# A change to a kernel

A Trainium2 kernel in raw Bass. Each change is traced through the code before it is run; then its result is given, and at the end why.

## The inputs

From the reference program:

~~~python
kernel_name = 'mk_gnn_preln_d1_gnn_r8_38d407'
_drawn_inputs = setup_inputs
def setup_inputs(seed: int=0):
    np.random.seed(seed)
    _w = jnp.asarray
    def _rec_inputs():
        import jax
        import jax.numpy as jnp
        _gk = jax.random.key(seed)
        x = -0.0001006 + 1 * jax.random.normal(jax.random.fold_in(_gk, 1), (6250, 96), jnp.float32)
        _s = jax.random.randint(jax.random.fold_in(_gk, 2), (50000,), 0, 6250, jnp.int32)
        _d = jax.random.randint(jax.random.fold_in(_gk, 3), (50000,), 0, 6250, jnp.int32)
        _loop = jnp.arange(6250, dtype=jnp.int32)
        src = jnp.concatenate([_s, _d, _loop])
        dst = jnp.concatenate([_d, _s, _loop])
        _o = jnp.argsort(dst, stable=True)
        src = src[_o]
        dst = dst[_o]
        edge_attr_96 = 5.93493e-05 + 1.00006 * jax.random.normal(jax.random.fold_in(_gk, 11), (106250, 96), jnp.float32)
        return (x, src, dst, edge_attr_96)
    x, src, dst, edge_attr_96 = _rec_inputs()
    def _L0_gnn_setup():
        import jax, jax.numpy as jnp
        import numpy as np
        N_NODES = 6250
        N_EDGES = 100000
        NIN = 96
        NOUT = 96
        key = jax.random.key(seed)
        ks = jax.random.split(key, 10)
        s = 1.0 / np.sqrt(NIN)
        so = 1.0 / np.sqrt(NOUT)
        return {'x': jax.random.normal(ks[0], (N_NODES, NIN), dtype=jnp.float32), 'edge_index': jax.random.randint(ks[1], (2, N_EDGES), 0, N_NODES, dtype=jnp.int64), 'edge_attr': jax.random.normal(ks[2], (N_EDGES, NIN), dtype=jnp.float32), 'W_edge': jax.random.uniform(ks[3], (NIN, NIN), jnp.float32, -s, s), 'b_edge': jax.random.uniform(ks[4], (NIN,), jnp.float32, -s, s), 'eps': jnp.zeros((), dtype=jnp.float32), 'W1': jax.random.uniform(ks[5], (NOUT, NIN), jnp.float32, -s, s), 'b1': jax.random.uniform(ks[6], (NOUT,), jnp.float32, -s, s), 'W2': jax.random.uniform(ks[7], (NOUT, NOUT), jnp.float32, -so, so), 'b2': jax.random.uniform(ks[8], (NOUT,), jnp.float32, -so, so)}
    _L0_gnn_all = _L0_gnn_setup()
    _L0_gnn_in = {k: v for k, v in _L0_gnn_all.items() if k in ('W_edge', 'b_edge', 'eps', 'W1', 'b1', 'W2', 'b2')}
    del _L0_gnn_all
    return {'x': x, 'src': src, 'dst': dst, 'edge_attr_96': edge_attr_96, 'L0_gnn_W_edge': _L0_gnn_in['W_edge'], 'L0_gnn_b_edge': _L0_gnn_in['b_edge'], 'L0_gnn_eps': _L0_gnn_in['eps'], 'L0_gnn_W1': _L0_gnn_in['W1'], 'L0_gnn_b1': _L0_gnn_in['b1'], 'L0_gnn_W2': _L0_gnn_in['W2'], 'L0_gnn_b2': _L0_gnn_in['b2']}
def setup_inputs(seed=0):
    import zlib
    import numpy as np
    out = dict(_drawn_inputs(seed))
    spreads = {}
    factors = {'L0_gnn_b1': 6.168}
    for name, (base, spread) in spreads.items():
        noise = np.random.default_rng([zlib.crc32(name.encode()), seed]).standard_normal(out[name].shape)
        drawn = base * np.exp(spread * noise) if base else spread * noise
        out[name] = jnp.asarray(drawn.astype(out[name].dtype))
    for name, factor in factors.items():
        out[name] = (out[name] * factor).astype(out[name].dtype)
    return out
~~~

## The kernel

This version passes the check below. Lines that stand in the diff are not repeated here, as marked.

~~~python
from contextlib import ExitStack
import numpy as np
import concourse.bass as bass
from concourse import mybir
ALU = mybir.AluOpType
# ... lines 6 to 11 stand in the diff
HALF_TILES = 5
WINDOW = 128
# ... lines 14 to 20 stand in the diff
NODE_RUN = 5
# ... lines 22 to 50 stand in the diff
                       if i < len(halves[k])) for i in range(len(halves[g]))] for g in range(GROUPS)]
# ... lines 52 to 60 stand in the diff
        def sb(name, shape, dt=F32):
            return ctx.enter_context(nc.sbuf_tensor(name, shape, dt))
        def psum(name, shape, dt=F32):
            return ctx.enter_context(nc.psum_tensor(name, shape, dt))
        def sem(name):
            return ctx.enter_context(nc.semaphore(name))
        x_all = sb("x_all", [NP, COLS * D])
        h_all = sb("h_all", [NP, COLS * D])
        stats = sb("stats", [NP, COLS, 6])
        raw_stats = sb("raw_stats", [128, GROUP_TILES, 6])
        mean2 = sb("mean2", [128, COLS + GROUP_TILES])
        gap = sb("gap", [128, COLS + GROUP_TILES])
        spread2 = sb("spread2", [128, COLS + GROUP_TILES])
        std = sb("std", [128, COLS + GROUP_TILES])
        rstd = sb("rstd", [128, COLS + GROUP_TILES])
# ... lines 76 to 82 stand in the diff
        w1 = sb("w1", [D, D])
        b1_col = sb("b1_col", [D, 1])
        w2 = sb("w2", [D + 1, WINDOW])
        ident = sb("ident", [128, 128])
        iota_sb = sb("iota_sb", [128, WINDOW])
        dst_by_row = sb("dst_by_row", [BOUND_ROWS, dst_rows.shape[1]], I32)
        first_last = sb("first_last", [BOUND_ROWS, 2])
        bounds_f = sb("bounds_f", [128, 2 * BOUND_ROWS])
        bounds_i = sb("bounds_i", [1, 2 * BOUND_ROWS], I32)
        src_all = sb("src_all", [128, TILES + 1], I32)
        dst_all = sb("dst_all", [128, TILES + 1], I32)
# ... lines 94 to 111 stand in the diff
        dst_in = sem("dst_in")
        dst_rows_in = sem("dst_rows_in")
        weights_in = sem("weights_in")
        ident_made = sem("ident_made")
        iota_made = sem("iota_made")
        iota_copied = sem("iota_copied")
        ones_set = sem("ones_set")
        hidden_ones_set = sem("hidden_ones_set")
        dve_step = sem("dve_step")
        var_ready = sem("var_ready")
        std_done = sem("std_done")
        norm_ready = sem("norm_ready")
        h_done = sem("h_done")
        table_stored = sem("table_stored")
        raw_var_ready = sem("raw_var_ready")
        raw_std_done = sem("raw_std_done")
        raw_norm_ready = sem("raw_norm_ready")
        raw_h_done = sem("raw_h_done")
        bounds_min_max = sem("bounds_min_max")
        bounds_spread = sem("bounds_spread")
        bounds_ready = sem("bounds_ready")
        one_eps_set = sem("one_eps_set")
        h_turned = sem("h_turned")
        h_turned_copied = sem("h_turned_copied")
# ... lines 136 to 141 stand in the diff
        tail_gather_in = sem("tail_gather_in")
        tail_edge_done = sem("tail_edge_done")
        tail_added = sem("tail_added")
        tail_relu_done = sem("tail_relu_done")
        edge_done = sem("edge_done")
        added = sem("added")
        relu_done = sem("relu_done")
        select_made = sem("select_made")
        agg_done = sem("agg_done")
        agg_copied = sem("agg_copied")
        fold_done = sem("fold_done")
        acc_summed = sem("acc_summed")
        offsets_made = sem("offsets_made")
        acc_final = sem("acc_final")
        mlp_relu_done = sem("mlp_relu_done")
        mlp2_done = sem("mlp2_done")
        result_done = sem("result_done")
        stored = sem("stored")
        x_dram = x.rearrange("(p j) d -> p (j d)", p=NP)
# ... lines 161 to 175 stand in the diff
        def _(sp):
            sp.dma_start(src_all[:, 0:first_tiles], src_tiles[:, 0:first_tiles]).then_inc(src_first_in, 16)
            for c in range(LN_CHUNKS):
# ... lines 179 to 200 stand in the diff
                    sp.dma_start(out_dram[a:b, c, :], x_blocks[a:b, c, :]).then_inc(stored, 16)
            sp.wait_ge(stored, 16 * BLOCKS * len(spread))
        @block.gpsimd
        def _(pool):
            nc.gpsimd.memset(ident[:], 0.0).then_inc(ident_made, 1)
            pool.wait_ge(ident_made, 1)
# ... lines 207 to 212 stand in the diff
                tile = first_tile[g] + t
                nc.gpsimd.indirect_dma_start(
                    out=gathered[slot][:, t * D:(t + 1) * D], out_offset=None, in_=table,
                    in_offset=bass.IndirectOffsetOnAxis(ap=src_all[:, tile:tile + 1], axis=0),
                ).then_inc(gather_in[slot][half], 16)
            pool.wait_ge(src_first_in, 16)
            for g in range(RAW_GROUPS):
                for t in range(GROUP_TILES):
                    gather(x, g, t)
            pool.wait_ge(src_rest_in, 16)
            pool.wait_ge(table_stored, 16 * len(spread) * LN_CHUNKS)
            nc.gpsimd.indirect_dma_start(
                out=tail_gathered[:], out_offset=None, in_=h_table,
                in_offset=bass.IndirectOffsetOnAxis(ap=src_all[0:TAIL, TILES:TILES + 1], axis=0),
            ).then_inc(tail_gather_in, 16)
            for g in range(RAW_GROUPS, GROUPS):
                if g >= GATHER_RING:
                    pool.wait_ge(added, adds_to[g - GATHER_RING + 1])
                for t in range(sizes[g]):
                    gather(h_table, g, t)
        @block.scalar
        def _(act):
            act.dma_start(w_edge[0:D, :], w_edge_t).then_inc(weights_in, 16)
            act.dma_start(w_edge[D:D + 1, :], b_edge.rearrange("(a d) -> a d", a=1)).then_inc(weights_in, 16)
            act.dma_start(scale_eps[:], eps.rearrange("(a b) -> a b", a=1).broadcast_to((D, 1))).then_inc(weights_in, 16)
            act.dma_start(w1[:], w1_t).then_inc(weights_in, 16)
            act.dma_start(b1_col[:], b1.rearrange("(d a) -> d a", a=1)).then_inc(weights_in, 16)
            act.dma_start(w2[0:D, 0:D], w2_t).then_inc(weights_in, 16)
            act.dma_start(w2[D:D + 1, 0:D], b2.rearrange("(a d) -> a d", a=1)).then_inc(weights_in, 16)
# ... lines 242 to 248 stand in the diff
                nc.scalar.activation(std[0:NP, cols], spread2[0:NP, cols], ACT.Sqrt, bias=eps_col[0:NP, :],
                                     scale=1.0 / D).then_inc(std_done, 1)
                act.wait_ge(norm_ready, c + 1)
                for col in range(c * LN_COLS, (c + 1) * LN_COLS):
                    at = slice(col * D, (col + 1) * D)
                    last = nc.scalar.activation(h_all[:, at], x_all[:, at], ACT.Relu,
                                                bias=shift[0:NP, col:col + 1], scale=rstd[0:NP, col:col + 1])
                last.then_inc(h_done, 1)
# ... lines 257 to 265 stand in the diff
            base = COLS
            for g in range(GROUPS):
                if g < RAW_GROUPS:
                    act.wait_ge(raw_var_ready, g + 1)
                    nc.scalar.activation(std[:, base:base + GROUP_TILES], spread2[:, base:base + GROUP_TILES], ACT.Sqrt,
                                         bias=eps_col[:], scale=1.0 / D).then_inc(raw_std_done, 1)
                    act.wait_ge(raw_norm_ready, g + 1)
                    for t in range(GROUP_TILES):
                        tile = gathered[g][:, t * D:(t + 1) * D]
                        last = nc.scalar.activation(tile, tile, ACT.Relu, bias=shift[:, base + t:base + t + 1],
                                                    scale=rstd[:, base + t:base + t + 1])
# ... lines 277 to 283 stand in the diff
                    nc.scalar.activation(msg_tail[:], msg_tail[:], ACT.Relu).then_inc(tail_relu_done, 1)
                if BASE_FROM <= g < BASE_FROM + BASES:
                    if g == BASE_FROM:
                        act.wait_ge(one_eps_set, 1)
                    turned_copy(g - BASE_FROM)
            act.wait_ge(acc_final, 1)
            act.wait_ge(hidden_ones_set, 1)
            for c in range(BLOCKS):
                cols = slice(c * BLOCK, (c + 1) * BLOCK)
                nc.scalar.activation(hidden[0:D, cols], acc[:, cols], ACT.Relu,
                                     bias=b1_col[:, 0:1]).then_inc(mlp_relu_done, 1)
        @block.tensor
        def _(pe):
            def edge_features(g):
                pe.wait_ge(edges_in[g % EDGE_RING], 16 * (g // EDGE_RING + 1))
                for t in range(sizes[g]):
                    at = (t % HALF_TILES) * D
                    mm = pe.matmul(edge_ps[g % 2][t // HALF_TILES][:, at:at + D],
# ... lines 302 to 307 stand in the diff
            edge_features(1)
            pe.wait_ge(tail_in, 16)
            pe.wait_ge(iota_copied, 1)
            pe.matmul(tail_ps[0:TAIL, :], edge_tail_in[:], w_edge[:], start=True, stop=True).then_inc(tail_edge_done, 1)
# ... lines 312 to 318 stand in the diff
            pe.wait_ge(bounds_ready, 2)
            window = pe.alloc_register("pe_window")
            pe.reg_mov(window, 1)
            def sum_windows(g, tiles, first, last):
# ... lines 323 to 362 stand in the diff
                    make_base(g - BASE_FROM)
            for c in range(BLOCKS):
                pe.wait_ge(mlp_relu_done, c + 1)
                if c >= 4:
                    pe.wait_ge(result_done, c - 3)
                for i in range(RUN):
                    mm = pe.matmul(edge_ps[c % 2][c // 2 % 2][0:NP, i * D:i * D + WINDOW], hidden_nodes[:, c, i, :],
                                   w2[:], start=True, stop=True)
                mm.then_inc(mlp2_done, 1)
        @block.vector
        def _(dve):
            steps = [0]
            def ordered(instruction):
                steps[0] += 1
                instruction.then_inc(dve_step, 1)
                dve.wait_ge(dve_step, steps[0])
            nc.vector.memset(eps_col[:], LN_EPS)
            nc.vector.memset(w2[:, D:WINDOW], 0.0)
            for b in range(EDGE_RING):
                nc.vector.memset(edge_in[b][D:D + 1, :], 1.0)
            nc.vector.memset(edge_tail_in[D:D + 1, :], 1.0).then_inc(ones_set, 1)
            def combine(of, at, count, parts):
                cols = slice(at, at + count)
                nc.vector.tensor_tensor(gap[0:parts, cols], of[:, :, 1], of[:, :, 4], ALU.subtract)
                nc.vector.tensor_tensor(spread2[0:parts, cols], of[:, :, 2], of[:, :, 5], ALU.add)
                ordered(nc.vector.tensor_tensor(mean2[0:parts, cols], of[:, :, 1], of[:, :, 4], ALU.add))
                ordered(nc.vector.tensor_tensor(gap[0:parts, cols], gap[0:parts, cols], gap[0:parts, cols], ALU.mult))
                return nc.vector.scalar_tensor_tensor(spread2[0:parts, cols], gap[0:parts, cols], D / 4.0,
                                                      spread2[0:parts, cols], ALU.mult, ALU.add)
            def scale_and_shift(at, count, parts):
                cols = slice(at, at + count)
                ordered(nc.vector.reciprocal(rstd[0:parts, cols], std[0:parts, cols]))
                return nc.vector.scalar_tensor_tensor(shift[0:parts, cols], mean2[0:parts, cols], -0.5,
                                                      rstd[0:parts, cols], ALU.mult, ALU.mult)
            for c in range(LN_CHUNKS):
                dve.wait_ge(x_in[c], 16 * len(spread))
                for col in range(c * LN_COLS, (c + 1) * LN_COLS):
                    last = nc.vector.bn_stats(stats[:, col, :], x_all[:, col * D:(col + 1) * D])
                ordered(last)
                combine(stats[:, c * LN_COLS:(c + 1) * LN_COLS, :], c * LN_COLS, LN_COLS, NP).then_inc(var_ready, 1)
                if c >= 1:
                    dve.wait_ge(std_done, c)
                    scale_and_shift((c - 1) * LN_COLS, LN_COLS, NP).then_inc(norm_ready, 1)
            dve.wait_ge(std_done, LN_CHUNKS)
            scale_and_shift((LN_CHUNKS - 1) * LN_COLS, LN_COLS, NP).then_inc(norm_ready, 1)
            nc.vector.memset(acc[:], 0.0).then_inc(acc_summed, 1)
            dve.wait_ge(dst_rows_in, 16)
            nc.vector.tensor_reduce(first_last[:, 0:1], dst_by_row[:], AX.X, ALU.min).then_inc(bounds_min_max, 1)
            nc.vector.tensor_reduce(first_last[:, 1:2], dst_by_row[:], AX.X, ALU.max).then_inc(bounds_min_max, 1)
# ... lines 412 to 459 stand in the diff
                first = dve.value_load(bounds_i[0:1, g:g + 1], min_val=0, max_val=N - 1)
                last_dst = dve.value_load(bounds_i[0:1, BOUND_ROWS + g:BOUND_ROWS + g + 1], min_val=0, max_val=N - 1)
                if g < RAW_GROUPS:
                    if g >= 1:
                        dve.wait_ge(raw_h_done, g)
                    for t in range(GROUP_TILES):
                        dve.wait_ge(gather_in[slot][t // HALF_TILES], 16 * gathers_to[g][t // HALF_TILES])
                        last = nc.vector.bn_stats(raw_stats[:, t, :], gathered[slot][:, t * D:(t + 1) * D])
                    ordered(last)
                    combine(raw_stats[:], base_col, GROUP_TILES, 128).then_inc(raw_var_ready, 1)
# ... lines 470 to 475 stand in the diff
                    nc.vector.tensor_tensor(msg[g % 2][:, t0 * D:t1 * D], edge_ps[g % 2][i][:, 0:(t1 - t0) * D],
                                            gathered[slot][:, t0 * D:t1 * D], ALU.add).then_inc(added, 1)
                if g == RAW_GROUPS:
                    dve.wait_ge(tail_edge_done, 1)
# ... lines 480 to 489 stand in the diff
            nc.vector.memset(eps_col[:], 0.0).then_inc(acc_final, 1)
            dve.wait_ge(x_again_in, 16 * len(spread))
            for c in range(BLOCKS):
                dve.wait_ge(mlp2_done, c + 1)
                nc.vector.tensor_tensor(x_blocks[:, c, :], x_blocks[:, c, :], edge_ps[c % 2][c // 2 % 2][0:NP, 0:RUN * D],
                                        ALU.add).then_inc(result_done, 1)
def kernel(x, src, dst, edge_attr_96, L0_gnn_W_edge, L0_gnn_b_edge, L0_gnn_eps, L0_gnn_W1, L0_gnn_b1, L0_gnn_W2,
           L0_gnn_b2):
    import concourse.bacc as bacc
# ... lines 499 to 517 stand in the diff
        "b_edge": np.asarray(L0_gnn_b_edge),
        "eps": np.asarray(L0_gnn_eps).reshape(1),
        "w1_t": np.asarray(L0_gnn_W1).T,
        "b1": np.asarray(L0_gnn_b1),
        "w2_t": np.asarray(L0_gnn_W2).T,
        "b2": np.asarray(L0_gnn_b2),
    }
    nc = bacc.Bacc("TRN2", target_bir_lowering=False, num_devices=1)
    arrays, args = {}, {}
    for name, a in laid_out.items():
        a = np.ascontiguousarray(a)
        arrays[f"{name}_dram"] = a
        args[name] = nc.dram_tensor(f"{name}_dram", a.shape, mybir.dt.from_np(a.dtype), kind="ExternalInput").ap()
    out = nc.dram_tensor("out_dram", x.shape, F32, kind="ExternalOutput").ap()
    gnn_layer(nc, out=out, **args)
    result = run_bass_kernel_spmd(nc, [arrays], core_ids=[0])
    return result.results[0]["out_dram"]
~~~

## The check

Each version is built for the chip and then run in the instruction-level simulator with its race detector on. The run must end, and the outputs must be finite and agree with the reference within bounds. A version can fail by a data race, a semaphore race, a deadlock, NaN or inf, wrong values, a read of memory that it has not written, or a refusal by the build. The simulator fills memory that was never written with NaN and refuses most reads of bytes that still belong to an earlier tile.

## Change 1, to the kernel above

~~~diff
--- before.py
+++ after.py
@@ -6,6 +6,7 @@
 ACT = mybir.ActivationFunctionType
 F32 = mybir.dt.float32
 I32 = mybir.dt.int32
+BF16 = mybir.dt.bfloat16
 AX = mybir.AxisListType
 EDGE_TILE = 128
 GROUP_TILES = 10
@@ -14,7 +15,11 @@
 BANK = 512
 LN_EPS = 1e-5
 RAW_GROUPS = 3
-LAST_TILES = 5
+LAST_TILES = 6
+PE_FROM = 7
+PE_AHEAD = 2
+SRC_CHUNK = 17
+SPLITS = 3
 GATHER_RING = 5
 EDGE_RING = 3
 NODE_PARTS = 125
@@ -22,29 +27,35 @@
 LN_COLS = 10
 BASE_COLS = 4
 BASE_FROM = 2
-BOUND_ROWS = 96
+BOUND_ROWS = 80
 def engine_spread(parts):
     whole = parts - parts % 16
     return [(0, whole)] + ([(whole, parts)] if whole < parts else [])
 def group_sizes(tiles):
-    ends = 2 * LAST_TILES
-    whole = (tiles - ends) // GROUP_TILES
-    return [GROUP_TILES] * whole + [LAST_TILES] * ((tiles - whole * GROUP_TILES) // LAST_TILES)
-def gnn_layer(nc, x, edge_t, src_tiles, dst_tiles, dst_rows, w_edge_t, b_edge,
+    rest = tiles - 2 * LAST_TILES - PE_FROM * GROUP_TILES
+    paired = rest // (GROUP_TILES + 1)
+    assert paired * (GROUP_TILES + 1) == rest
+    return [(GROUP_TILES, 0)] * PE_FROM + [(GROUP_TILES, 1)] * paired + [(LAST_TILES, 0)] * 2
+def gnn_layer(nc, x, edge_t, src_tiles, pe_src, dst_tiles, dst_rows, w_edge_t, b_edge,
               eps, w1_t, b1, w2_t, b2, out):
     N, D = x.shape
     E = edge_t.shape[1]
     TILES, TAIL = E // EDGE_TILE, E % EDGE_TILE
-    sizes = group_sizes(TILES)
+    pairs = group_sizes(TILES)
+    sizes = [by_pool for by_pool, _ in pairs]
+    tiles_of = [by_pool + by_pe for by_pool, by_pe in pairs]
+    pe_index = [sum(by_pe for _, by_pe in pairs[:g]) if pairs[g][1] else None for g in range(len(pairs))]
+    PE_TILES = sum(by_pe for _, by_pe in pairs)
     GROUPS = len(sizes)
     LAST = GROUPS - 1
-    GE = GROUP_TILES * EDGE_TILE
+    MOST = max(tiles_of)
+    GE = MOST * EDGE_TILE
     NP, RUN = NODE_PARTS, NODE_RUN
     BLOCK = NP * RUN
     BLOCKS = N // BLOCK
     COLS = N // NP
     HALF = HALF_TILES * D
-    first_tile = [sum(sizes[:g]) for g in range(GROUPS)]
+    first_tile = [sum(tiles_of[:g]) for g in range(GROUPS)]
     halves = [[(t, min(t + HALF_TILES, n)) for t in range(0, n, HALF_TILES)] for n in sizes]
     adds_to = [sum(len(h) for h in halves[:g]) for g in range(GROUPS + 1)]
     gathers_to = [[sum(halves[k][i][1] - halves[k][i][0] for k in range(g % GATHER_RING, g + 1, GATHER_RING)
@@ -52,9 +63,12 @@
     base_steps = [(j, min(j + BASE_COLS, COLS)) for j in range(0, COLS, BASE_COLS)]
     BASES = len(base_steps)
     LN_CHUNKS = COLS // LN_COLS
-    assert sum(sizes) == TILES and N == BLOCKS * BLOCK and COLS % LN_COLS == 0 and GROUPS <= BOUND_ROWS
+    SRC_CHUNKS = PE_TILES // SRC_CHUNK
+    HS = SPLITS * D
+    SRCS = SRC_CHUNK * EDGE_TILE
+    assert sum(tiles_of) == TILES and PE_TILES % SRC_CHUNK == 0 and PE_FROM >= LN_CHUNKS + 1 and N == BLOCKS * BLOCK and COLS % LN_COLS == 0 and GROUPS <= BOUND_ROWS
     assert 0 < TAIL and HALF <= BANK and D + WINDOW // 4 == WINDOW and (RUN - 1) * D + WINDOW <= BANK
-    assert BASE_FROM + BASES < GROUPS and BASE_COLS * NP <= BANK
+    assert BASE_FROM + BASES < GROUPS and BASE_COLS * NP <= BANK and 2 * SRCS <= COLS * D
     spread = engine_spread(NP)
     h_table = nc.dram_tensor("h_table", (N, D), F32, kind="Internal").ap()
     with ExitStack() as ctx:
@@ -76,7 +90,11 @@
         shift = sb("shift", [128, COLS + GROUP_TILES])
         eps_col = sb("eps_col", [128, 1])
         acc = sb("acc", [D, N + WINDOW])
-        h_turned_sb = [sb(f"h_turned_sb{b}", [D, BASE_COLS * NP]) for b in range(2)]
+        h_turned_sb = sb("h_turned_sb", [D, BASE_COLS * NP])
+        hs_or_hidden = sb("hs_or_hidden", [128, COLS * HS // 2])
+        left_over = sb("left_over", [NP, LN_COLS * D])
+        onehot = [sb(f"onehot{b}", [NP, COLS, EDGE_TILE], BF16) for b in range(2)]
+        first_node = sb("first_node", [128, 1])
         scale_eps = sb("scale_eps", [D, 1])
         scale_one_eps = sb("scale_one_eps", [D, 1])
         w_edge = sb("w_edge", [D + 1, D])
@@ -94,18 +112,17 @@
         dst_rel = sb("dst_rel", [128, TILES + 1])
         edge_in = [sb(f"edge_in{b}", [D + 1, GE]) for b in range(EDGE_RING)]
         gathered = [sb(f"gathered{b}", [128, GROUP_TILES * D]) for b in range(GATHER_RING)]
-        msg = [sb(f"msg{b}", [128, GROUP_TILES * D]) for b in range(2)]
-        select = sb("select", [128, GROUP_TILES + 1, WINDOW])
+        msg = [sb(f"msg{b}", [128, MOST * D]) for b in range(2)]
+        select = sb("select", [128, MOST, WINDOW])
         agg_sb = sb("agg_sb", [D, WINDOW])
         edge_tail_in = sb("edge_tail_in", [D + 1, TAIL])
         tail_gathered = sb("tail_gathered", [TAIL, D])
         msg_tail = sb("msg_tail", [TAIL, D])
-        hidden = sb("hidden", [D + 1, N])
         edge_ps = [[psum(f"edge_ps{b}{i}", [128, BANK]) for i in range(2)] for b in range(2)]
-        agg_ps = psum("agg_ps", [128, BANK])
-        z_ps = psum("z_ps", [128, BANK])
-        iota_ps = psum("iota_ps", [128, BANK])
-        work_ps = psum("work_ps", [128, BANK])
+        pe_ps = psum("pe_ps", [128, BANK])
+        iota_bank = psum("iota_bank", [128, BANK])
+        sums_ps = psum("sums_ps", [128, BANK])
+        base_ps = psum("base_ps", [128, BANK])
         src_first_in = sem("src_first_in")
         src_rest_in = sem("src_rest_in")
         x_in = [sem(f"x_in{c}") for c in range(LN_CHUNKS)]
@@ -136,6 +153,12 @@
         base_made = sem("base_made")
         base_added = sem("base_added")
         x_again_in = sem("x_again_in")
+        split_step = sem("split_step")
+        hs_made = sem("hs_made")
+        pe_src_in = sem("pe_src_in")
+        node_made = sem("node_made")
+        onehot_made = sem("onehot_made")
+        pe_gathered = sem("pe_gathered")
         edges_in = [sem(f"edges_in{b}") for b in range(EDGE_RING)]
         gather_in = [[sem(f"gather_in{b}{i}") for i in range(2)] for b in range(GATHER_RING)]
         tail_in = sem("tail_in")
@@ -161,15 +184,23 @@
         table_dram = h_table.rearrange("(p j) d -> p (j d)", p=NP)
         x_by_block = x.rearrange("(w p i) d -> p w (i d)", p=NP, i=RUN)
         out_dram = out.rearrange("(w p i) d -> p w (i d)", p=NP, i=RUN)
-        x_blocks = x_all[:].rearrange("p (w c) -> p w c", w=BLOCKS)
+        agg_ps = sums_ps[:, 0:WINDOW]
+        z_ps = sums_ps[:, WINDOW:2 * WINDOW]
+        tail_ps = pe_ps[:, 0:D]
+        bounds_ps = base_ps[:, 0:2 * BOUND_ROWS]
+        iota_ps = iota_bank[:, 0:WINDOW]
+        x_blocks = h_all[:].rearrange("p (w c) -> p w c", w=BLOCKS)
+        src_row = x_all[:, 0:SRCS].bitcast(I32)
+        node_of = x_all[:, SRCS:2 * SRCS].bitcast(BF16)
+        hs = hs_or_hidden[0:NP, :].bitcast(BF16).rearrange("p (j c) -> p j c", c=HS)
+        hidden = hs_or_hidden[0:D + 1, 0:N]
         acc_nodes = acc[:, 0:N].rearrange("f (p j) -> f j p", p=NP)
-        hidden_nodes = hidden[:].rearrange("f (w p i) -> f w i p", p=NP, i=RUN)
-        tail_ps = iota_ps[:, WINDOW:WINDOW + D]
+        hidden_nodes = hidden.rearrange("f (w p i) -> f w i p", p=NP, i=RUN)
         first_tiles = RAW_GROUPS * GROUP_TILES
         def chunk_of(c):
             return slice(c * LN_COLS * D, (c + 1) * LN_COLS * D)
         def edges_of(g):
-            return edge_t[:, first_tile[g] * EDGE_TILE:(first_tile[g] + sizes[g]) * EDGE_TILE]
+            return edge_t[:, first_tile[g] * EDGE_TILE:(first_tile[g] + tiles_of[g]) * EDGE_TILE]
         N_WEIGHTS = 7
         block = ctx.enter_context(nc.Block())
         @block.sync
@@ -179,22 +210,32 @@
                 for a, b in spread:
                     sp.dma_start(x_all[a:b, chunk_of(c)], x_dram[a:b, chunk_of(c)]).then_inc(x_in[c], 16)
             sp.dma_start(dst_all[:], dst_tiles).then_inc(dst_in, 16)
-            sp.dma_start(edge_in[0][0:D, :], edges_of(0)).then_inc(edges_in[0], 16)
+            sp.dma_start(edge_in[0][0:D, 0:GROUP_TILES * EDGE_TILE], edges_of(0)).then_inc(edges_in[0], 16)
             sp.dma_start(src_all[:, first_tiles:TILES + 1], src_tiles[:, first_tiles:TILES + 1]).then_inc(src_rest_in, 16)
             for g in range(1, EDGE_RING):
-                sp.dma_start(edge_in[g][0:D, :], edges_of(g)).then_inc(edges_in[g], 16)
+                sp.dma_start(edge_in[g][0:D, 0:GROUP_TILES * EDGE_TILE], edges_of(g)).then_inc(edges_in[g], 16)
             for c in range(LN_CHUNKS):
                 sp.wait_ge(h_done, c + 1)
                 for a, b in spread:
                     sp.dma_start(table_dram[a:b, chunk_of(c)], h_all[a:b, chunk_of(c)]).then_inc(table_stored, 16)
+            def load_pe_src(c):
+                for a, b in spread:
+                    sp.dma_start(src_row[a:b, :], pe_src[c:c + 1, :].broadcast_to((b - a, SRCS))).then_inc(pe_src_in, 16)
+            load_pe_src(0)
             for g in range(EDGE_RING, GROUPS):
                 sp.wait_ge(edge_done, g - EDGE_RING + 1)
-                n = sizes[g] * EDGE_TILE
+                if pe_index[g - EDGE_RING] is not None:
+                    sp.wait_ge(pe_gathered, pe_index[g - EDGE_RING] + 1)
+                n = tiles_of[g] * EDGE_TILE
                 sp.dma_start(edge_in[g % EDGE_RING][0:D, 0:n], edges_of(g)).then_inc(edges_in[g % EDGE_RING], 16)
-                if g == BASE_FROM + BASES:
-                    sp.wait_ge(table_stored, 16 * len(spread) * LN_CHUNKS)
+                if g == BASE_FROM + BASES + EDGE_RING:
+                    sp.wait_ge(h_turned, BASES)
+                    sp.wait_ge(hs_made, LN_CHUNKS)
                     for a, b in spread:
                         sp.dma_start(x_blocks[a:b, :, :], x_by_block[a:b, :, :]).then_inc(x_again_in, 16)
+                if pe_index[g] is not None and pe_index[g] % SRC_CHUNK == 0 and pe_index[g] + SRC_CHUNK < PE_TILES:
+                    sp.wait_ge(node_made, pe_index[g] // SRC_CHUNK + 1)
+                    load_pe_src(pe_index[g] // SRC_CHUNK + 1)
             for c in range(BLOCKS):
                 sp.wait_ge(result_done, c + 1)
                 for a, b in spread:
@@ -207,6 +248,8 @@
             nc.gpsimd.affine_select(out=ident[:], in_=ident[:], compare_op=ALU.not_equal, fill=1.0, base=0,
                                     pattern=[[-1, 128]], channel_multiplier=1).then_inc(ident_made, 1)
             nc.gpsimd.iota(iota_sb[:], [[1, WINDOW]], base=0, channel_multiplier=0,
+                           allow_small_or_imprecise_dtypes=True).then_inc(iota_made, 1)
+            nc.gpsimd.iota(first_node[:], [[0, 1]], base=0, channel_multiplier=COLS,
                            allow_small_or_imprecise_dtypes=True).then_inc(iota_made, 1)
             def gather(table, g, t):
                 slot, half = g % GATHER_RING, t // HALF_TILES
@@ -242,7 +285,7 @@
             act.dma_start(dst_by_row[:], dst_rows).then_inc(dst_rows_in, 16)
             act.dma_start(edge_tail_in[0:D, :], edge_t[:, TILES * EDGE_TILE:E]).then_inc(tail_in, 16)
             act.wait_ge(iota_made, 1)
-            nc.scalar.copy(iota_ps[:, 0:WINDOW], iota_sb[:]).then_inc(iota_copied, 1)
+            nc.scalar.copy(iota_ps, iota_sb[:]).then_inc(iota_copied, 1)
             def norm_chunk(c):
                 cols = slice(c * LN_COLS, (c + 1) * LN_COLS)
                 act.wait_ge(var_ready, c + 1)
@@ -257,9 +300,7 @@
             def turned_copy(k):
                 n = (base_steps[k][1] - base_steps[k][0]) * NP
                 act.wait_ge(h_turned, k + 1)
-                if k >= 2:
-                    act.wait_ge(base_made, k - 1)
-                nc.scalar.activation(h_turned_sb[k % 2][:, 0:n], work_ps[0:D, 0:n], ACT.Copy,
+                nc.scalar.activation(h_turned_sb[:, 0:n], base_ps[0:D, 0:n], ACT.Copy,
                                      scale=scale_one_eps[:, 0:1]).then_inc(h_turned_copied, 1)
             for c in range(LN_CHUNKS):
                 norm_chunk(c)
@@ -277,7 +318,8 @@
                     last.then_inc(raw_h_done, 1)
                 for i in range(len(halves[g])):
                     act.wait_ge(added, adds_to[g] + i + 1)
-                    half = msg[g % 2][:, i * HALF:(i + 1) * HALF]
+                    ends = halves[g][i][1] if i + 1 < len(halves[g]) else tiles_of[g]
+                    half = msg[g % 2][:, halves[g][i][0] * D:ends * D]
                     nc.scalar.activation(half, half, ACT.Relu).then_inc(relu_done, 1)
                 if g == RAW_GROUPS:
                     act.wait_ge(tail_added, 1)
@@ -302,6 +344,14 @@
                                    edge_in[g % EDGE_RING][:, t * EDGE_TILE:(t + 1) * EDGE_TILE], w_edge[:],
                                    start=True, stop=True)
                 mm.then_inc(edge_done, 1)
+            def gather_by_matmul(g):
+                k = pe_index[g]
+                pe.wait_ge(onehot_made, k + 1)
+                for j in range(COLS):
+                    pe.matmul(pe_ps[:, 0:HS], onehot[k % 2][:, j, :], hs[:, j, :],
+                              start=(j == 0), stop=(j == COLS - 1))
+                pe.matmul(pe_ps[:, 0:D], edge_in[g % EDGE_RING][:, sizes[g] * EDGE_TILE:tiles_of[g] * EDGE_TILE],
+                          w_edge[:], start=False, stop=True).then_inc(pe_gathered, 1)
             pe.wait_ge(weights_in, 16 * N_WEIGHTS)
             pe.wait_ge(ones_set, 1)
             edge_features(0)
@@ -312,7 +362,7 @@
             pe.wait_ge(ident_made, 2)
             pe.wait_ge(bounds_min_max, 2)
             for k in range(2):
-                mm = pe.matmul(z_ps[:, k * BOUND_ROWS:(k + 1) * BOUND_ROWS],
+                mm = pe.matmul(bounds_ps[:, k * BOUND_ROWS:(k + 1) * BOUND_ROWS],
                                first_last[:, k:k + 1].broadcast_to((BOUND_ROWS, 128)),
                                ident[0:BOUND_ROWS, 0:BOUND_ROWS], start=True, stop=True)
             mm.then_inc(bounds_spread, 1)
@@ -323,40 +373,41 @@
                 with pe.Fori(first, last + 1, WINDOW):
                     this_window = pe.snap(window)
                     pe.wait_ge(select_made, this_window)
+                    pe.wait_ge(acc_summed, this_window)
                     for t in range(tiles):
-                        data, rows = (msg[g % 2][:, t * D:(t + 1) * D], 128) if t < sizes[g] else (msg_tail[:], TAIL)
-                        mm = pe.matmul(agg_ps[0:D, 0:WINDOW], data, select[0:rows, t, :],
+                        data, rows = (msg[g % 2][:, t * D:(t + 1) * D], 128) if t < tiles_of[g] else (msg_tail[:], TAIL)
+                        mm = pe.matmul(agg_ps[0:D, :], data, select[0:rows, t, :],
                                        start=(t == 0), stop=(t == tiles - 1))
                     mm.then_inc(agg_done, 1)
                     pe.wait_ge(agg_copied, this_window)
-                    pe.wait_ge(acc_summed, this_window)
-                    pe.matmul(z_ps[0:D, 0:WINDOW], w1[:], agg_sb[:], start=True, stop=True).then_inc(fold_done, 1)
+                    pe.matmul(z_ps[0:D, :], w1[:], agg_sb[:], start=True, stop=True).then_inc(fold_done, 1)
                     pe.reg_add(window, window, 1)
             def turn_base(k):
                 j0, j1 = base_steps[k]
                 pe.wait_ge(h_done, (j1 - 1) // LN_COLS + 1)
                 if k >= 1:
-                    pe.wait_ge(h_turned_copied, k)
+                    pe.wait_ge(base_added, k)
                 for j in range(j0, j1):
-                    mm = pe.transpose(work_ps[0:D, (j - j0) * NP:(j - j0 + 1) * NP], h_all[:, j * D:(j + 1) * D],
+                    mm = pe.transpose(base_ps[0:D, (j - j0) * NP:(j - j0 + 1) * NP], h_all[:, j * D:(j + 1) * D],
                                       ident[0:NP, 0:NP])
                 mm.then_inc(h_turned, 1)
             def make_base(k):
                 n = (base_steps[k][1] - base_steps[k][0]) * NP
                 pe.wait_ge(h_turned_copied, k + 1)
-                pe.wait_ge(acc_summed, pe.snap(window))
-                pe.matmul(z_ps[0:D, 0:n], w1[:], h_turned_sb[k % 2][:, 0:n], start=True, stop=True).then_inc(base_made, 1)
+                pe.matmul(base_ps[0:D, 0:n], w1[:], h_turned_sb[:, 0:n], start=True, stop=True).then_inc(base_made, 1)
             for g in range(GROUPS):
                 first = pe.value_load(bounds_i[0:1, g:g + 1], min_val=0, max_val=N - 1)
                 last = pe.value_load(bounds_i[0:1, BOUND_ROWS + g:BOUND_ROWS + g + 1], min_val=0, max_val=N - 1)
                 pe.wait_ge(relu_done, adds_to[g + 1])
                 if g == LAST:
                     pe.wait_ge(tail_relu_done, 1)
-                if BASE_FROM < g <= BASE_FROM + BASES:
-                    pe.wait_ge(base_added, g - BASE_FROM)
-                sum_windows(g, sizes[g] + (g == LAST), first, last)
+                sum_windows(g, tiles_of[g] + (g == LAST), first, last)
                 if BASE_FROM <= g < BASE_FROM + BASES:
                     turn_base(g - BASE_FROM)
+                if g + 1 < GROUPS and pe_index[g + 1] is not None:
+                    if pe_index[g + 1] == 0:
+                        pe.wait_ge(hs_made, LN_CHUNKS)
+                    gather_by_matmul(g + 1)
                 if g + 2 < GROUPS:
                     edge_features(g + 2)
                 if BASE_FROM <= g < BASE_FROM + BASES:
@@ -412,48 +463,86 @@
             dve.wait_ge(weights_in, 16 * N_WEIGHTS)
             nc.vector.tensor_scalar(scale_one_eps[:], scale_eps[:], 1.0, None, ALU.add).then_inc(one_eps_set, 1)
             dve.wait_ge(bounds_spread, 1)
-            nc.vector.tensor_copy(bounds_f[:], z_ps[:, 0:2 * BOUND_ROWS]).then_inc(bounds_ready, 1)
-            nc.vector.tensor_copy(bounds_i[:], z_ps[0:1, 0:2 * BOUND_ROWS]).then_inc(bounds_ready, 1)
+            nc.vector.tensor_copy(bounds_f[:], bounds_ps).then_inc(bounds_ready, 1)
+            nc.vector.tensor_copy(bounds_i[:], bounds_ps[0:1, :]).then_inc(bounds_ready, 1)
             dve.wait_ge(bounds_ready, 2)
             dve.wait_ge(dst_in, 16)
-            whole = sizes.count(GROUP_TILES)
-            nc.vector.tensor_tensor(
-                dst_rel[:, 0:whole * GROUP_TILES].rearrange("p (g t) -> p g t", t=GROUP_TILES),
-                dst_all[:, 0:whole * GROUP_TILES].rearrange("p (g t) -> p g t", t=GROUP_TILES),
-                bounds_f[:, 0:whole].unsqueeze(2).broadcast_to((128, whole, GROUP_TILES)), ALU.subtract)
-            for g in range(whole, GROUPS):
-                cols = slice(first_tile[g], first_tile[g] + sizes[g] + (g == LAST))
-                made = nc.vector.tensor_scalar(dst_rel[:, cols], dst_all[:, cols], bounds_f[:, g:g + 1], None, ALU.subtract)
-            made.then_inc(offsets_made, 1)
+            runs = [(0, PE_FROM), (PE_FROM, GROUPS - 2), (GROUPS - 2, GROUPS - 1)]
+            for g0, g1 in runs:
+                n = tiles_of[g0]
+                cols = slice(first_tile[g0], first_tile[g0] + (g1 - g0) * n)
+                nc.vector.tensor_tensor(
+                    dst_rel[:, cols].rearrange("p (g t) -> p g t", t=n),
+                    dst_all[:, cols].rearrange("p (g t) -> p g t", t=n),
+                    bounds_f[:, g0:g1].unsqueeze(2).broadcast_to((128, g1 - g0, n)), ALU.subtract)
+            cols = slice(first_tile[LAST], TILES + 1)
+            nc.vector.tensor_scalar(dst_rel[:, cols], dst_all[:, cols], bounds_f[:, LAST:LAST + 1], None,
+                                    ALU.subtract).then_inc(offsets_made, 1)
             dve.wait_ge(iota_copied, 1)
+            def make_select(at, tiles):
+                nc.vector.tensor_tensor(
+                    select[:, 0:tiles, :],
+                    iota_ps.unsqueeze(1).broadcast_to((128, tiles, WINDOW)),
+                    dst_rel[:, bass.ds(at, tiles)].unsqueeze(2).broadcast_to((128, tiles, WINDOW)),
+                    ALU.is_equal).then_inc(select_made, 1)
+            dve.wait_ge(offsets_made, 1)
+            make_select(0, tiles_of[0])
             window = dve.alloc_register("dve_window")
             dve.reg_mov(window, 1)
-            def sum_windows(g, tiles, first, last):
+            over = dve.alloc_register("dve_over")
+            def sum_windows(g, first, last):
                 at = first_tile[g]
+                tiles = tiles_of[g] + (g == LAST)
+                step = 0 if g == LAST else tiles
+                widest = tiles if g == LAST else max(tiles, tiles_of[g + 1] + (g + 1 == LAST))
                 with dve.Fori(first, last + 1, WINDOW) as base:
                     this_window = dve.snap(window)
-                    dve.wait_ge(offsets_made, this_window)
-                    nc.vector.tensor_tensor(
-                        select[:, 0:tiles, :],
-                        iota_ps[:, 0:WINDOW].unsqueeze(1).broadcast_to((128, tiles, WINDOW)),
-                        dst_rel[:, at:at + tiles].unsqueeze(2).broadcast_to((128, tiles, WINDOW)),
-                        ALU.is_equal).then_inc(select_made, 1)
                     dve.wait_ge(agg_done, this_window)
-                    nc.vector.tensor_copy(agg_sb[:], agg_ps[0:D, 0:WINDOW]).then_inc(agg_copied, 1)
+                    nc.vector.tensor_copy(agg_sb[:], agg_ps[0:D, :]).then_inc(agg_copied, 1)
                     nc.vector.tensor_scalar(dst_rel[:, at:at + tiles], dst_rel[:, at:at + tiles], float(-WINDOW), None,
                                             ALU.add).then_inc(offsets_made, 1)
+                    dve.reg_mov(over, last - base - WINDOW)
+                    dve.reg_alu(over, over, 31, ALU.logical_shift_right)
+                    dve.reg_mul(over, over, step)
+                    dve.wait_ge(offsets_made, this_window + 1)
+                    dve.reg_add(over, over, at)
+                    make_select(dve.snap(over, min_val=at, max_val=at + step), widest)
                     dve.wait_ge(fold_done, this_window)
                     dve.wait_ge(acc_summed, this_window)
                     nc.vector.tensor_tensor(acc[:, bass.ds(base, WINDOW)], acc[:, bass.ds(base, WINDOW)],
-                                            z_ps[0:D, 0:WINDOW], ALU.add).then_inc(acc_summed, 1)
+                                            z_ps[0:D, :], ALU.add).then_inc(acc_summed, 1)
                     dve.reg_add(window, window, 1)
             def add_base(k):
                 j0, j1 = base_steps[k]
                 dve.wait_ge(base_made, k + 1)
                 dve.wait_ge(acc_summed, dve.snap(window))
                 nc.vector.tensor_tensor(acc_nodes[:, j0:j1, :], acc_nodes[:, j0:j1, :],
-                                        z_ps[0:D, 0:(j1 - j0) * NP].rearrange("f (j p) -> f j p", p=NP),
+                                        base_ps[0:D, 0:(j1 - j0) * NP].rearrange("f (j p) -> f j p", p=NP),
                                         ALU.add).then_inc(base_added, 1)
+            def split_table(c):
+                h = h_all[:, chunk_of(c)].rearrange("p (j d) -> p j d", d=D)
+                left = left_over[:].rearrange("p (j d) -> p j d", d=D)
+                cols = slice(c * LN_COLS, (c + 1) * LN_COLS)
+                dve.wait_ge(h_done, c + 1)
+                ordered(nc.vector.tensor_copy(hs[:, cols, 0:D], h))
+                ordered(nc.vector.tensor_tensor(left, h, hs[:, cols, 0:D], ALU.subtract))
+                ordered(nc.vector.tensor_copy(hs[:, cols, D:2 * D], left))
+                ordered(nc.vector.tensor_tensor(left, left, hs[:, cols, D:2 * D], ALU.subtract))
+                nc.vector.tensor_copy(hs[:, cols, 2 * D:HS], left).then_inc(hs_made, 1)
+            def find_nodes(c):
+                dve.wait_ge(pe_src_in, 16 * len(spread) * (c + 1))
+                at = (c % 2) * SRCS
+                nc.vector.tensor_scalar(node_of[:, at:at + SRCS], src_row, first_node[0:NP, 0:1], -1.0,
+                                        ALU.subtract, ALU.max).then_inc(node_made, 1)
+                dve.wait_ge(node_made, c + 1)
+            def make_onehot(k):
+                at = (k // SRC_CHUNK % 2) * SRCS + k % SRC_CHUNK * EDGE_TILE
+                if k >= 2:
+                    dve.wait_ge(pe_gathered, k - 1)
+                for j in range(COLS):
+                    last = nc.vector.tensor_scalar(onehot[k % 2][:, j, :], node_of[:, at:at + EDGE_TILE], float(j), None,
+                                                   ALU.is_equal)
+                last.then_inc(onehot_made, 1)
             base_col = COLS
             for g in range(GROUPS):
                 slot = g % GATHER_RING
@@ -470,6 +559,10 @@
                     dve.wait_ge(raw_std_done, g + 1)
                     scale_and_shift(base_col, GROUP_TILES, 128).then_inc(raw_norm_ready, 1)
                     dve.wait_ge(raw_h_done, g + 1)
+                if pe_index[g] is not None:
+                    dve.wait_ge(pe_gathered, pe_index[g] + 1)
+                    nc.vector.tensor_reduce(msg[g % 2][:, sizes[g] * D:tiles_of[g] * D],
+                                            pe_ps[:, 0:HS].rearrange("p (s d) -> p d s", s=SPLITS), AX.X, ALU.add)
                 dve.wait_ge(edge_done, g + 1)
                 for i, (t0, t1) in enumerate(halves[g]):
                     dve.wait_ge(gather_in[slot][i], 16 * gathers_to[g][i])
@@ -480,10 +573,19 @@
                     dve.wait_ge(tail_gather_in, 16)
                     nc.vector.tensor_tensor(msg_tail[:], tail_ps[0:TAIL, :], tail_gathered[:],
                                             ALU.add).then_inc(tail_added, 1)
+                if g + PE_AHEAD < GROUPS and pe_index[g + PE_AHEAD] is not None:
+                    k = pe_index[g + PE_AHEAD]
+                    if k % SRC_CHUNK == 0:
+                        find_nodes(k // SRC_CHUNK)
+                    make_onehot(k)
+                if g == LAST - 1:
+                    dve.wait_ge(pe_gathered, PE_TILES)
                     nc.vector.memset(hidden[D:D + 1, :], 1.0).then_inc(hidden_ones_set, 1)
                 if BASE_FROM < g <= BASE_FROM + BASES:
                     dve.wait_ge(base_added, g - BASE_FROM)
-                sum_windows(g, sizes[g] + (g == LAST), first, last_dst)
+                sum_windows(g, first, last_dst)
+                if g < LN_CHUNKS:
+                    split_table(g)
                 if BASE_FROM <= g < BASE_FROM + BASES:
                     add_base(g - BASE_FROM)
             dve.wait_ge(acc_summed, dve.snap(window))
@@ -499,19 +601,21 @@
     from concourse.bass_utils import run_bass_kernel_spmd
     x, src, dst, edge = (np.asarray(a) for a in (x, src, dst, edge_attr_96))
     E, D = edge.shape
-    sizes = group_sizes(E // EDGE_TILE)
+    pairs = group_sizes(E // EDGE_TILE)
+    ends = np.cumsum([by_pool + by_pe for by_pool, by_pe in pairs])
+    pe_tiles = [end - 1 for end, (_, by_pe) in zip(ends, pairs) if by_pe]
     def by_tile(index):
         tiles = -(-E // EDGE_TILE)
         return np.pad(index, (0, tiles * EDGE_TILE - E)).reshape(tiles, EDGE_TILE).T
     def by_group(index):
-        ends = np.cumsum(sizes) * EDGE_TILE
-        ends[-1] = E
-        rows = [np.resize(part, GROUP_TILES * EDGE_TILE) for part in np.split(index, ends[:-1])]
+        bounds = ends * EDGE_TILE
+        rows = [np.resize(part, (GROUP_TILES + 1) * EDGE_TILE) for part in np.split(index, bounds[:-1])]
         return np.stack(rows + rows[-1:] * (BOUND_ROWS - len(rows)))
     laid_out = {
         "x": x,
         "edge_t": edge.T,
         "src_tiles": by_tile(src),
+        "pe_src": by_tile(src).T[pe_tiles].reshape(-1, SRC_CHUNK * EDGE_TILE),
         "dst_tiles": by_tile(dst),
         "dst_rows": by_group(dst),
         "w_edge_t": np.asarray(L0_gnn_W_edge).T,
~~~

### Trace

1. Hunks in the diff's order.
- Constants: BF16, LAST_TILES 6, PE_FROM 7, PE_AHEAD 2, SRC_CHUNK 17, SPLITS 3, BOUND_ROWS 80.
- `group_sizes` returns pairs; each middle group gains one tile gathered by matmul.
- SBUF: new `hs_or_hidden`, `left_over`, `onehot`, `first_node`; one `h_turned_sb`; `edge_in`, `msg` resized.
- PSUM: `pe_ps`, `iota_bank`, `sums_ps`, `base_ps`; `agg_ps` and `z_ps` share a bank.
- Semaphores added, among them `hs_made`, `pe_src_in`, `node_made`, `onehot_made`, `pe_gathered`.
- Views: `x_blocks` moves to `h_all`; `src_row` and `node_of` lie in `x_all`; `hs` and `hidden` alias.
- SP: `load_pe_src`, a `pe_gathered` wait, a later x reload with other waits.
- Pool: a second iota, into `first_node`, also increments `iota_made`.
- ACT, PE and DVE: relu ends, `gather_by_matmul`, base through one bank, selects made one window ahead, `split_table`, `find_nodes`, `make_onehot`, a reduce. Host: `pe_src`, rows.

2. Shapes. TILES = 830 and TAIL = 10. rest = 830 - 12 - 70 = 748 = 68 * 11, so GROUPS = 77, PE_TILES = 68, and there are 4 source chunks. The asserts hold: 77 <= 80, PE_FROM 7 >= 6, 2 * 2176 = 4352 <= 4800. The eight PSUM tensors take eight banks. The largest new SBUF pieces are 28800, 25600 and 3840 bytes; all listed tensors add up to about 198 KB, below 208 KiB.

3. Is the shared bank `sums_ps` raced? In window w, PE waits for `select_made` and `acc_summed` at w before the agg matmuls. The memset gives `acc_summed` 1 and each add one more, so the z read of window w-1 is finished. The z matmul waits for `agg_copied` w, so the agg read is also finished. Closed by the moved `pe.wait_ge(acc_summed, this_window)`.

4. Is a select made early overwritten or wrong? The first `make_select(0, 10)` gives `select_made` 1. Window w writes the next after `agg_done` w, when PE has read the old one, and after `offsets_made` w+1 (1 initially, one per window). `last - base - WINDOW` is negative exactly in the last window; shifted right by 31 it is 1, and the offset moves by `step`. For g = 74 the read is 818..829; for g = 75 it is at most 824..831, with 831 columns present. For g = 76 step is 0. In bounds.

5. Base path. `bounds_ps` uses columns 0..160 of `base_ps`, and PE waits for `bounds_ready` 2 before the loop. `turn_base(k)` waits for `base_added` k, the ACT copy for `h_turned` k+1, `make_base` for `h_turned_copied` k+1, and `add_base` for `base_made` k+1. The single `h_turned_sb` is rewritten only after `base_added` k, hence after `base_made` k read it. DVE runs `add_base(k)` after windows of group k+2, and PE reaches `make_base(k)` without needing a later DVE step. No cycle.

6. Matmul gather, first trip. DVE g = 5 runs `find_nodes(0)` and `make_onehot(0)`; PE g = 6 waits for `hs_made` 5 (splits at g = 0..4) and `onehot_made` 1. DVE g = 7 waits for `pe_gathered` 1. Middle: k = 17 belongs to g = 24, made at DVE g = 22; it waits for `pe_gathered` 16, index 15, finished at PE g = 21. Last: k = 67 belongs to g = 74, issued at PE g = 73. SP at g = 7, 24 and 41 waits for `node_made` 1, 2, 3, reached at DVE g = 5, 22, 39 with edges already loaded. Progress holds.

7. Does the pe tile give right values? The table is laid out p-major, node = 50p + j. `src - 50p` equals j in 0..49 for one p; bf16 holds these exactly and cannot round a larger integer below 50. The three bf16 splits go to 288 columns. On the chip the edge matmul with `start=False` adds onto columns 0..95, whose bits are still set; the Trainium skill's PSUM page says `last_mm` changes nothing on hardware. The reduce adds the three splits. The relu range extends to `tiles_of[g]`. Right on the chip.

8. Bank `pe_ps`. `tail_ps` is read by DVE at g = 3; PE first overwrites it at g = 6, after `relu_done` of group 6. The reduce of group g precedes `added`, which leads to `relu_done`, before `gather_by_matmul(g + 1)`. Ordered.

9. The x reload lost its `table_stored` wait. Do table stores still read `h_all`? It comes at g = 18 after `h_turned` 13, which lies behind the relu of group 14, its adds, its gathers, and the pool's `pool.wait_ge(table_stored, ...)`. Ordered through that chain; `hs_made` 5 covers the splits.

10. Aliases. `src_row` is loaded after `h_done` 5, so x_all's readers are finished. `hidden` is first written after `pe_gathered` 68, and ACT waits for `hidden_ones_set`. `edge_in` is refilled after `edge_done` and `pe_gathered` of group g-3.

11. Who orders `first_node`? Pool writes it with an iota that raises `iota_made` to 2. The only wait on `iota_made` is ACT's `act.wait_ge(iota_made, 1)`, met by the first iota. `find_nodes` reads `first_node[0:NP, 0:1]` after waiting for `pe_src_in`, which SP's DMAs raise after `h_done`. Nothing in that wait concerns the second iota.

12. Could an indirect chain close it? Pool later issues gathers, and DVE waits on `gather_in`. That passes through program order from iota to DMA issue, without a wait. The skill's GPSIMD page says completion of a Pool instruction does not hold back the next one and that cores are not synchronized. A gather's increment comes from the DMA, not from a later iota-like completion. So the iota's completion is not proved before the DVE read, although in time it is very early. Whether the detector counts the Pool order as enough is not shown.

13. Weighing. Slots and counts close, the accesses to the banks are ordered, and the values are right on the chip. On the chip the values would be correct on a usual schedule. The one access left with no wait is the DVE read of `first_node`, whose second `iota_made` increment nobody awaits. The forecast is a data race report there, with real doubt because Pool's later gathers may be accepted as ordering.

Verdict before the run: it fails with a data race (chance of passing: 50 in 100).

### Result

The version failed with a data race.

~~~text
RaceCondition: Single-core race (core 0)
READ(first_node) without proper synchronization with prior op WRITE(first_node) which is Pool instruction #9, but this READ is only synchronized with Pool instructions through #8.
Prior Instruction I-352 :  PL Iota out=[dt.float32@first_node_set:[[1, 128], [1, 1]]] pattern=[[0, 1]] base=0 channel_multiplier=50  update:S[iota_made]++1
Current Instruction I-11918 : DVE TensorScalarPtr wait:S[pe_src_in]>=32 out=[dt.bfloat16@x_all_set+4352:[[9600, 125], [1, 2176]]] in=[dt.int32@x_all_set:[[4800, 125], [1, 2176]], dt.float32@first_node_set:[[1, 125], [1, 1]], -1] op0=AluOpType.subtract reverse0=False op1=AluOpType.max reverse1=False apply_transpose=False is_tensor_scalar_addr=False is_scalar_tensor_tensor=False is_tensor_tensor_scan=False negate_second_output=False  update:S[node_made]++1
~~~

## Why change 1 failed

Another version passed the same check. Against the failing version:

~~~diff
--- before.py
+++ after.py
@@ -349,7 +349,7 @@
                 pe.wait_ge(onehot_made, k + 1)
                 for j in range(COLS):
                     pe.matmul(pe_ps[:, 0:HS], onehot[k % 2][:, j, :], hs[:, j, :],
-                              start=(j == 0), stop=(j == COLS - 1))
+                              start=(j == 0), stop=False)
                 pe.matmul(pe_ps[:, 0:D], edge_in[g % EDGE_RING][:, sizes[g] * EDGE_TILE:tiles_of[g] * EDGE_TILE],
                           w_edge[:], start=False, stop=True).then_inc(pe_gathered, 1)
             pe.wait_ge(weights_in, 16 * N_WEIGHTS)
@@ -479,6 +479,7 @@
             nc.vector.tensor_scalar(dst_rel[:, cols], dst_all[:, cols], bounds_f[:, LAST:LAST + 1], None,
                                     ALU.subtract).then_inc(offsets_made, 1)
             dve.wait_ge(iota_copied, 1)
+            dve.wait_ge(iota_made, 2)
             def make_select(at, tiles):
                 nc.vector.tensor_tensor(
                     select[:, 0:tiles, :],
~~~

The change adds a second Pool iota, into `first_node`, which raises `iota_made` to 2. The printed code waits on that semaphore only in ACT, with `act.wait_ge(iota_made, 1)`, and the first iota, into `iota_sb`, meets that wait.

DVE inherits it through `dve.wait_ge(iota_copied, 1)`, which fits the message's "only synchronized with Pool instructions through #8". The write is #9, I-352. `find_nodes(0)`, run by DVE in group 5, waits for `pe_src_in` 32 and then reads `first_node[0:NP, 0:1]` in I-11918. That semaphore reports the SP loads of `src_row` and says nothing of the iota.

DVE has by then also waited for `gather_in`, whose gathers Pool issued after the iota. Those increments come from DMA completion, and by the message they do not vouch for an earlier Pool compute instruction.

The deciding rule comes from the message: the read must be synchronized with the write, here with Pool instructions through #9. `dve.wait_ge(iota_made, 2)` supplies this before the group loop and is a real cure. The other line that differs gives the split matmuls `stop=False`; it touches neither `first_node` nor any semaphore, so it has no part in removing the race. The earlier passing kernel had no `first_node`.

Harm on a chip is unclear and not run. The iota is issued long before the read, but the Trainium skill's GPSIMD page says consecutive Pool instructions are no barrier between Q7 cores.

The trace in hindsight. Step 11 decided it: ACT's wait is met by the first iota, and `pe_src_in` says nothing of the second. Recounted and right are 830 tiles, 77 groups, 68 PE tiles, `node_made` 1, 2, 3 at groups 5, 22, 39, and the ends of the selects read as half-open ranges. Step 12's open doubt, "Whether the detector counts the Pool order as enough is not shown", is settled: the gathers issued after the iota did not count. Step 11's "The only wait on `iota_made`" covers printed lines only; the message agrees with it. No second fault was named.

To carry over. When a change adds another producer to an existing semaphore, check that a consumer of the new buffer waits for the raised count, directly or through a chain. A wait on DMAs that the same Pool queue issued later did not count here as completion of the Pool write.
